# A change to a kernel

A Trainium2 kernel in Tile for eight cores. Each change is traced through the code before it is run; then its result is given, and at the end why.

## The inputs

From the reference program:

~~~python
kernel_name = 'mk_vit_tower_d1_tok_img1024_r4_e47d9e'
~~~

The reference program's inputs, by name, type and shape, before any split over the cores:

~~~text
x: bfloat16 [64, 3, 96, 96]
L0_tok_cls_token: bfloat16 [1, 1, 256]
L0_tok_cls_pos_embedding: bfloat16 [1, 1, 256]
L0_tok_ln1_g: bfloat16 [768]
L0_tok_ln1_b: bfloat16 [768]
L0_tok_W: bfloat16 [768, 256]
L0_tok_bias: bfloat16 [256]
L0_tok_ln2_g: bfloat16 [256]
L0_tok_ln2_b: bfloat16 [256]
L0_attn_Wqkv: bfloat16 [256, 768]
L0_attn_bqkv: bfloat16 [768]
L0_attn_Wout: bfloat16 [256, 256]
L0_attn_bout: bfloat16 [256]
L0_ffn_W1: bfloat16 [1024, 256]
L0_ffn_b1: bfloat16 [1024]
L0_ffn_W2: bfloat16 [256, 1024]
L0_ffn_b2: bfloat16 [256]
~~~

## The kernel

This version passes the check below. Parts that the changes do not touch are left out, as marked.

~~~python
from contextlib import ExitStack
import numpy as np
import ml_dtypes
import concourse.bass as bass
import concourse.tile as tile
from concourse import mybir
from concourse.libnrt import PhysicalAddress
from concourse.replica_groups import get_dma_mask_from_physical
ACT = mybir.ActivationFunctionType
ALU = mybir.AluOpType
AX = mybir.AxisListType
F32 = mybir.dt.float32
BF = mybir.dt.bfloat16
EPS = 1e-5
MAGIC = 12582912.0
B, NT, D, NH = 8, 37, 256, 16
TOK = B * NT
TILES = [(0, 111), (111, 111), (222, 74)]
PAD = 27
def input_shard_spec():
    return {"x": (("core_a", "core_b", "hbm"), None, None, None)}
def _tables():
# ... lines 23 to 27 left out
    pe = np.concatenate([np.sin(xv), np.cos(xv), np.sin(yv), np.cos(yv)], axis=1)
    pe37 = np.concatenate([np.zeros((1, 256)), pe], axis=0)
    inv = 1.0 / (f32(10000.0) ** (np.arange(0, 16, 2, dtype=f32) / f32(16)))
    fr = np.arange(37, dtype=f32)[:, None] * inv[None]
    emb = np.concatenate([fr, fr], axis=1)
# ... lines 33 to 38 left out
    nsel = -(p[:, None] == 1).astype(f32)
    cf = np.concatenate([cosT, sinT, hm, pe111, nsel], axis=1).astype(f32)
# ... lines 41 to 46 left out
    cb = np.concatenate([np.eye(128), rows, cosT, sinT], axis=1).astype(ml_dtypes.bfloat16)
    return cf, cb
def _phys_on_chip(arm, rank):
    want = arm.logical - arm.logical % 8 + rank
    base = arm.pa.phys - arm.pa.phys % 8
    for k in range(8):
        pa = PhysicalAddress.from_phys(base + k, arm.pa.node_id)
        if pa.to_logical() == want:
            return pa
    raise AssertionError
def kernel(tc, ins, outs):
    nc = tc.nc
    pe, ve, act, gp, sp = nc.tensor, nc.vector, nc.scalar, nc.gpsimd, nc.sync
    cf_np, cb_np = _tables()
    cf_d = nc.inline_tensor(cf_np, name="cf_table")
    cb_d = nc.inline_tensor(cb_np, name="cb_table")
    x, out = ins["x"], outs[0]
    A = lambda n: ins[n]
    out_rows = out[:, :, :].rearrange("b n d -> (b n) d")
    with (
        tc.sbuf_pool(name="sb", bufs=1) as sb,
        tc.psum_pool(name="pm", bufs=2) as pm,
        tc.psum_pool(name="pw", bufs=1) as pw,
        ExitStack() as phase,
    ):
        act.preload_act_table_set("natural_log_exp_and_others")
        def S(shape, dt, name):
            return sb.tile(shape, dt, name=name)
        def P(shape, dt=F32):
            return pm.tile(shape, dt, name="mm")
# ... lines 77 to 82 stand in the diff
        g1 = S([128, 2, 3], BF, "g1")
        bl1 = S([128, 2, 3], BF, "bl1")
        cb = S([128, cb_np.shape[1]], BF, "cb")
        cf = S([128, cf_np.shape[1]], F32, "cf")
        xv = x.rearrange("b c (t r) w -> c b t (r w)", r=8)
        onesb = S([128, 512], BF, "onesb")
        ve.memset(onesb[:], 1.0)
        sp.dma_start(out=Wt[:].rearrange("p t c d -> p t (c d)"), in_=A("L0_tok_W").rearrange("(t p c) d -> p t (c d)", p=128, c=3))
        act.dma_start(out=cb[:], in_=cb_d[:, :])
        sp.dma_start(out=X[:, 0, :], in_=xv[0])
        act.dma_start(out=X[:, 1, :], in_=xv[1])
# ... lines 94 to 121 stand in the diff
        cosH, sinH = cb[:, 350:387], cb[:, 387:424]
        cosT, sinT, hm = cf[:, 0:37], cf[:, 37:74], cf[:, 74:82]
        peT = cf[0:111, 82:338]
        nsel = cf[0:2, 338:339]
        ones1 = onesb[0:1, 0:128]
        ones2 = onesb[0:2, 0:111]
        onesc = onesb[:, 0:1]
        epsc = S([128, 1], F32, "epsc")
        ve.memset(epsc[:], EPS)
        XP = TOK + 37
        xT = S([128, 6, XP], BF, "xT")
        xsq = S([128, 6, XP], BF, "xsq")
        ve.memset(xT[:].rearrange("p k (b n) -> p k b n", n=NT)[:, :, :, 0:1], 0.0)
        for t_ in (xT, xsq):
            ve.memset(t_[:, :, TOK:], 0.0)
        aT = S([128, 2, TOK + PAD], BF, "aT")
        qT = S([128, 2, TOK + PAD], BF, "qT")
        kT = S([128, 2, TOK + PAD], BF, "kT")
        for t_ in (aT, qT, kT):
            ve.memset(t_[:, :, TOK:], 0.0)
        km = S([128, 2, 8, TOK + PAD], BF, "km")
# ... lines 143 to 207 stand in the diff
                for j in range(6):
                    pe.matmul(stp[:, k_, i : i + 1], lhsT=t_[:, j, 111 * i : 111 * i + 111], rhs=onesc, start=(j == 0), stop=(j == 5))
        sums = S([111, 3], F32, "sums")
        ve.tensor_copy(out=sums[:], in_=stp[:, 0, :])
        musq = S([111, 3], F32, "musq")
# ... lines 213 to 301 stand in the diff
            Wf = (W1, W2)[w][:].rearrange("p a b -> p (a b)")
            k_ = slice(1024 * half, 1024 * half + 1024)
            ta, tb = TA[w]
            ve.tensor_scalar(out=ta[:], in0=Wf[:, k_], scalar1=TH[w][:, 0:1], scalar2=None, op0=ALU.is_gt)
            ve.tensor_scalar(out=tb[:], in0=Wf[:, k_], scalar1=TH[w][:, 1:2], scalar2=None, op0=ALU.is_lt)
            ve.tensor_tensor(out=TB[w][:, k_], in0=ta[:], in1=tb[:], op=ALU.subtract)
        T1T = S([128, 2, 1024], BF, "T1T")
        T2T = S([128, 8, 256], BF, "T2T")
        t1v = TB[0][:].rearrange("p (a b) -> p a b", a=8)
        t2v = TB[1][:].rearrange("p (a b) -> p a b", a=2)
        def turn1(a0, c):
            ps = P([128, 4, 128], BF)
            for a_ in range(4):
                pe.transpose(ps[:, a_, :], t1v[:, a0 + a_, 128 * c : 128 * c + 128], ident)
            act.copy(T1T[:, c, 128 * a0 : 128 * a0 + 512], ps[:].rearrange("p a b -> p (a b)"))
        def turn2(a_, k0):
            ps = P([128, 4, 128], BF)
# ... lines 319 to 327 stand in the diff
        def qk_mm(which, c):
            col = 256 * which + 128 * c
            r_ = []
            for Wm in (Wqkv, Wrot):
                t_ = pE.tile([128, 512], F32, name="z")[:, 0:TOK]
                for kk in range(2):
                    pe.matmul(t_, lhsT=Wm[:, kk, col : col + 128], rhs=aT[:, kk, 0:TOK], start=(kk == 0), stop=(kk == 1))
                r_.append(t_)
            return r_
        qk = {(w, c): qk_mm(w, c) for w, c in ((1, 0), (1, 1), (0, 0))}
        for c in range(2):
            j = 2 + c
            pq, pr = qk[1, c]
            t1, t2 = S([128, TOK], BF, f"t1{j}"), S([128, TOK], BF, f"t2{j}")
            ve.scalar_tensor_tensor(out=v_(t1[:]), in0=v_(pq), scalar=bqc[:, j : j + 1], in1=cosB, op0=ALU.add, op1=ALU.mult)
            ve.scalar_tensor_tensor(out=v_(t2[:]), in0=v_(pr), scalar=brc[:, j : j + 1], in1=sinB, op0=ALU.add, op1=ALU.mult)
            ve.tensor_tensor(out=kT[:, c, 0:TOK], in0=t1[:], in1=t2[:], op=ALU.add)
        qk[0, 1] = qk_mm(0, 1)
        QB = {}
        for c in range(2):
            for k, (src, bias) in enumerate(zip(qk[0, c], (bqc, brc))):
                QB[c, k] = S([128, TOK], BF, f"qb{c}{k}")
                act.activation(out=QB[c, k][:], in_=src, func=ACT.Identity, bias=bias[:, c : c + 1])
        for v in range(8):
            o_, i_, s_ = km[:, :, v, 0:TOK], kT[:, :, 0:TOK], hm[:, v : v + 1]
            if v in (1, 3, 5):
                act.activation(out=o_, in_=i_, func=ACT.Copy, scale=s_)
            elif v == 7:
                gp.tensor_scalar(out=o_, in0=i_, scalar1=s_, scalar2=1.0, op0=ALU.mult, op1=ALU.mult)
            else:
                ve.tensor_scalar(out=o_, in0=i_, scalar1=s_, scalar2=None, op0=ALU.mult)
        for c in range(2):
            t1, t2 = S([128, TOK], BF, f"t1{c}"), S([128, TOK], BF, f"t2{c}")
# ... lines 361 to 377 stand in the diff
        pA = phase.enter_context(tc.psum_pool(name="pA", bufs=1, reuse_waits="tile"))
        atT = S([128, 2, TOK], BF, "atT")
        NMT, AT, AN = {}, {}, {}
        def score(g):
            for c in range(2):
                Sp = pS.tile([128, 512], F32, name="Sp")
                for i in range(2):
                    b = 2 * g + i
                    pe.matmul(Sp[64 * i : 64 * i + 64, 0:296], lhsT=qT[:, c, NT * b : NT * b + 64], rhs=km[:, c, :, NT * b : NT * b + 37], start=True, stop=True)
                ve.tensor_reduce(out=NM[g][:, 8 * c : 8 * c + 8], in_=Sp[:, 0:296].rearrange("p (h n) -> p h n", n=NT), axis=AX.X, op=ALU.max, negate=True)
        def turn_max(g):
            ps = PW([128, 128], BF)
            pe.transpose(ps[:], NM[g][:], ident)
            NMT[g] = S([128, 128], BF, f"nmT{g}")
            act.copy(NMT[g][:], ps[:])
        def scoreT(g, i):
            b = 2 * g + i
            st = pT.tile([128, 8, NT], F32, name="st")
            for c in range(2):
                for v in range(8):
                    pe.matmul(st[64 * c : 64 * c + 64, v, :], lhsT=sel[:, 8 * c + v, :], rhs=NMT[g][:, 64 * i : 64 * i + 37], start=True, stop=False)
                    pe.matmul(st[64 * c : 64 * c + 37, v, :], lhsT=km[:, c, v, NT * b : NT * b + 37], rhs=qT[:, c, NT * b : NT * b + 37], start=False, stop=True)
            act.activation(out=PT[:, b, 0:296], in_=st[:].rearrange("p h n -> p (h n)"), func=ACT.Exp, scale=0.25)
        def pv(g):
            at = pA.tile([128, 8, 34], F32, name="at")
            for i in range(2):
                b = 2 * g + i
                for v in range(8):
                    pe.matmul(at[64 * i : 64 * i + 64, v, :], lhsT=PT[:, b, NT * v : NT * v + 64], rhs=Vb[:, b, v, :], start=True, stop=True)
            AT[g] = at
        def norm(g):
            atv = AT[g][:].rearrange("p v (c e) -> p c v e", e=17)
            rc = S([128, 2, 8], F32, f"rc{g}")
            ve.reciprocal(out=rc[:].unsqueeze(3), in_=atv[:, :, :, 16:17])
            an = S([128, 2, 8, 16], BF, f"an{g}")
            ve.tensor_tensor(out=an[:], in0=atv[:, :, :, 0:16], in1=rc[:].unsqueeze(3).to_broadcast([128, 2, 8, 16]), op=ALU.mult)
            AN[g] = an
        def turn_out(g):
            ps = PW([128, 2, 128], BF)
            for c in range(2):
                pe.transpose(ps[:, c, :], AN[g][:, c].rearrange("p v e -> p (v e)"), ident)
            act.copy(
# ... lines 420 to 553 stand in the diff
                root = _phys_on_chip(arm, 0)
                if r == 0:
                    cc.wait_entry_barrier(synchronizes=[])
                    total = sum(bin(get_dma_mask_from_physical(_phys_on_chip(arm, s).phys, root.phys)).count("1") for s in range(1, 8))
                    for i in range(3):
                        cc.wait_inc(cc.sems[i], total, acquire=[land[i][:]])
                else:
                    for i in range(3):
                        cc.remote_dma(
                            land[i][:, r - 1, :], O[i][:], remote_sem=cc.sems[i], pid=root.pnc, routing_id=root.rid,
                            dma_engine_mask=get_dma_mask_from_physical(arm.pa.phys, root.phys),
                        )
        for i, (t0, n) in enumerate(TILES):
            dst = out_rows[TOK:, :].rearrange("(r m) d -> m r d", m=TOK)[t0 : t0 + n]
            sp.dma_start(out=dst, in_=land[i][:])
~~~

## The check

Each version is built for the chip and then run in the instruction-level simulator with its race detector on. The run must end, and the outputs must be finite and agree with the reference within bounds. A version can fail by a data race, a semaphore race, a deadlock, NaN or inf, wrong values, a read of memory that it has not written, or a refusal by the build. The simulator fills memory that was never written with NaN and refuses most reads of bytes that still belong to an earlier tile. Tile gives a tile its slot at its first write; tiles of one tag take their slots in the order in which the code first writes them, while other ready work may be reordered; a deadlock over slots is found when the kernel is built.

## Change 1, to the kernel above

~~~diff
--- before.py
+++ after.py
@@ -77,6 +77,9 @@
         def PW(shape, dt=F32):
             return pw.tile(shape, dt, name="pw")
         pE = phase.enter_context(tc.psum_pool(name="pE", bufs=5))
+        ET = mybir.EngineType
+        man = ExitStack()
+        man.enter_context(tc.manual_schedule(engines={ET.PE, ET.DVE, ET.Activation, ET.Pool}))
         X = S([96, 3, 768], BF, "X")
         Xr = S([96, 3, 6, 128], BF, "Xr")
         Wt = S([128, 2, 3, 256], BF, "Wt")
@@ -94,28 +97,30 @@
         sp.dma_start(out=X[:, 2, :], in_=xv[2])
         gp.dma_start(out=g1[:], in_=A("L0_tok_ln1_g").rearrange("(t p c) -> p t c", p=128, c=3))
         gp.dma_start(out=bl1[:], in_=A("L0_tok_ln1_b").rearrange("(t p c) -> p t c", p=128, c=3))
-        vecs = {}
-        for n in ("L0_tok_bias", "L0_tok_ln2_g", "L0_attn_bout", "L0_ffn_b2"):
-            vecs[n] = S([1, 256], BF, "v" + n)
-            gp.dma_start(out=vecs[n][:], in_=A(n).rearrange("(o d) -> o d", o=1))
         v3 = S([3, 256], BF, "v3")
+        vecs = {n: S([1, 256], BF, "v" + n) for n in ("L0_tok_bias", "L0_tok_ln2_g", "L0_attn_bout", "L0_ffn_b2")}
+        bq6 = S([6, 128], BF, "bq6")
+        b1r = S([2, 1024], BF, "b1r")
+        Wqkv = S([128, 2, 768], BF, "Wqkv")
+        Wout = S([128, 2, 256], BF, "Wout")
+        W1 = S([128, 8, 256], BF, "W1")
+        W2 = S([128, 2, 1024], BF, "W2")
+        row = lambda n: A(n).rearrange("(o d) -> o d", o=1)
+        act.dma_start(out=vecs["L0_tok_bias"][:], in_=row("L0_tok_bias"))
+        sp.dma_start(out=vecs["L0_tok_ln2_g"][:], in_=row("L0_tok_ln2_g"))
         gp.dma_start(out=v3[0:1, :], in_=A("L0_tok_cls_token").rearrange("a o d -> (a o) d"))
         gp.dma_start(out=v3[1:2, :], in_=A("L0_tok_cls_pos_embedding").rearrange("a o d -> (a o) d"))
-        gp.dma_start(out=v3[2:3, :], in_=A("L0_tok_ln2_b").rearrange("(o d) -> o d", o=1))
-        bq6 = S([6, 128], BF, "bq6")
+        gp.dma_start(out=v3[2:3, :], in_=row("L0_tok_ln2_b"))
         gp.dma_start(out=bq6[:], in_=A("L0_attn_bqkv").rearrange("(o d) -> o d", d=128))
-        b1r = S([2, 1024], BF, "b1r")
+        act.dma_start(out=cf[:], in_=cf_d[:, :])
+        sp.dma_start(out=Wqkv[:], in_=A("L0_attn_Wqkv").rearrange("(c p) d -> p c d", p=128))
+        sp.dma_start(out=Wout[:], in_=A("L0_attn_Wout").rearrange("(c p) d -> p c d", p=128))
+        gp.dma_start(out=vecs["L0_attn_bout"][:], in_=row("L0_attn_bout"))
+        gp.dma_start(out=vecs["L0_ffn_b2"][:], in_=row("L0_ffn_b2"))
+        sp.dma_start(out=W1[:], in_=A("L0_ffn_W1").rearrange("(c p) d -> p c d", p=128))
+        sp.dma_start(out=W2[:], in_=A("L0_ffn_W2").rearrange("(c p) d -> p c d", p=128))
         for o_ in range(2):
-            act.dma_start(out=b1r[o_ : o_ + 1, :], in_=A("L0_ffn_b1").rearrange("(o d) -> o d", o=1))
-        act.dma_start(out=cf[:], in_=cf_d[:, :])
-        Wqkv = S([128, 2, 768], BF, "Wqkv")
-        sp.dma_start(out=Wqkv[:], in_=A("L0_attn_Wqkv").rearrange("(c p) d -> p c d", p=128))
-        Wout = S([128, 2, 256], BF, "Wout")
-        sp.dma_start(out=Wout[:], in_=A("L0_attn_Wout").rearrange("(c p) d -> p c d", p=128))
-        W1 = S([128, 8, 256], BF, "W1")
-        sp.dma_start(out=W1[:], in_=A("L0_ffn_W1").rearrange("(c p) d -> p c d", p=128))
-        W2 = S([128, 2, 1024], BF, "W2")
-        sp.dma_start(out=W2[:], in_=A("L0_ffn_W2").rearrange("(c p) d -> p c d", p=128))
+            sp.dma_start(out=b1r[o_ : o_ + 1, :], in_=row("L0_ffn_b1"))
         ident = cb[:, 0:128]
         sel3 = cb[0:3, 128:239]
         selp = cb[0:1, 239:350]
@@ -143,65 +148,66 @@
         ve.memset(km[:, :, :, TOK:], 0.0)
         onesF = S([128, 128], F32, "onesF")
         ve.memset(onesF[:], 1.0)
-        NM = []
-        for g in range(4):
-            nm = S([128, 128], BF, f"nm{g}")
+        NM = [S([128, 128], BF, f"nm{g}") for g in range(4)]
+        for nm in NM:
             ve.memset(nm[:], 0.0)
-            NM.append(nm)
+        F16 = mybir.dt.float16
+        m1536 = S([128, 1], F32, "m1536")
+        ve.memset(m1536[:], -1536.0)
         Wrot = S([128, 2, 512], BF, "Wrot")
         wv_ = Wqkv[:, :, 0:512].rearrange("p c (h d two) -> p c h d two", d=8, two=2)
         wr_ = Wrot[:].rearrange("p c (h two d) -> p c h two d", d=8, two=2)
+        br4 = S([4, 128], BF, "br4")
+        b4 = bq6[0:4, :].rearrange("p (h d two) -> p h d two", d=8, two=2)
+        r4 = br4[:].rearrange("p (h two d) -> p h two d", d=8, two=2)
+        sel = S([128, 16, 64], BF, "sel")
+        Vb = S([128, B, 8, 34], BF, "Vb")
+        PT = S([128, B, 8 * NT + PAD], BF, "PT")
+        ident16 = S([128, 128], F16, "ident16")
+        gp.memset(sel[:], 0.0)
+        gp.tensor_copy(out=sel[:, :, 0:NT], in_=ident[:, 0:16].unsqueeze(2).to_broadcast([128, 16, NT]))
+        gp.tensor_scalar(out=r4[:, :, 0, :], in0=b4[:, :, :, 1], scalar1=-1.0, scalar2=1.0, op0=ALU.mult, op1=ALU.mult)
+        gp.tensor_copy(out=r4[:, :, 1, :], in_=b4[:, :, :, 0])
         for c in range(2):
             gp.tensor_scalar(out=wr_[:, c, :, 0, :], in0=wv_[:, c, :, :, 1], scalar1=-1.0, scalar2=1.0, op0=ALU.mult, op1=ALU.mult)
             gp.tensor_copy(out=wr_[:, c, :, 1, :], in_=wv_[:, c, :, :, 0])
-        br4 = S([4, 128], BF, "br4")
-        b4 = bq6[0:4, :].rearrange("p (h d two) -> p h d two", d=8, two=2)
-        r4 = br4[:].rearrange("p (h two d) -> p h two d", d=8, two=2)
-        gp.tensor_scalar(out=r4[:, :, 0, :], in0=b4[:, :, :, 1], scalar1=-1.0, scalar2=1.0, op0=ALU.mult, op1=ALU.mult)
-        gp.tensor_copy(out=r4[:, :, 1, :], in_=b4[:, :, :, 0])
-        sel = S([128, 16, 64], BF, "sel")
-        gp.memset(sel[:], 0.0)
-        gp.tensor_copy(out=sel[:, :, 0:NT], in_=ident[:, 0:16].unsqueeze(2).to_broadcast([128, 16, NT]))
-        Vb = S([128, B, 8, 34], BF, "Vb")
         gp.memset(Vb[:], 0.0)
         for hh in range(2):
             gp.memset(Vb[64 * hh : 64 * hh + 37, :, :, 17 * hh + 16 : 17 * hh + 17], 1.0)
-        PT = S([128, B, 8 * NT + PAD], BF, "PT")
         gp.memset(PT[:, :, 8 * NT :], 1.0)
-        F16 = mybir.dt.float16
-        ident16 = S([128, 128], F16, "ident16")
         gp.tensor_copy(out=ident16[:], in_=ident)
-        m1536 = S([128, 1], F32, "m1536")
-        ve.memset(m1536[:], -1536.0)
-        mhalf = S([111, 1], F32, "mhalf")
-        ve.memset(mhalf[:], -0.5)
-        def warm(k):
-            w_ = pE.tile([128, 512], F32, name="z")
+        def warm(w_, k):
             for _ in range(k):
                 pe.matmul(w_[:], lhsT=onesb[:, 0:128], rhs=onesb[:], start=True, stop=True)
-        warm(7)
+        warm(pE.tile([128, 512], F32, name="z"), 6)
         csp = PW([128, 256])
         for j in range(6):
             pe.matmul(csp[:], lhsT=g1[:, j % 2, j // 2 : j // 2 + 1].to_broadcast([128, 128]), rhs=Wt[:, j % 2, j // 2, :], start=(j == 0), stop=(j == 5))
         gU, gW = S([128, 6, 256], BF, "gU"), S([128, 6, 256], BF, "gW")
-        for j in range(6):
-            ve.tensor_scalar(out=gU[:, j, :], in0=Wt[:, j % 2, j // 2, :], scalar1=g1[:, j % 2, j // 2 : j // 2 + 1], scalar2=None, op0=ALU.mult)
         CSn = S([128, 256], BF, "CSn")
         act.activation(out=CSn[:], in_=csp[:], func=ACT.Copy, scale=-1.0 / 768.0)
+        for c, js in enumerate(((0, 1, 2), (3, 4), (5,))):
+            for j in js:
+                ve.tensor_scalar(out=gU[:, j, :], in0=Wt[:, j % 2, j // 2, :], scalar1=g1[:, j % 2, j // 2 : j // 2 + 1], scalar2=None, op0=ALU.mult)
+            ve.tensor_copy(out=Xr[:, c].rearrange("p w (r e) -> p w r e", r=8), in_=X[:, c, :].rearrange("p (r w e) -> p w r e", r=8, w=6))
+        zps = []
         for c in range(3):
-            ve.tensor_copy(out=Xr[:, c].rearrange("p w (r e) -> p w r e", r=8), in_=X[:, c, :].rearrange("p (r w e) -> p w r e", r=8, w=6))
-            ps = P([128, 6, 96], BF)
+            ps = pE.tile([128, 6, 96], BF, name="z") if c == 2 else P([128, 6, 96], BF)
             for w in range(6):
                 pe.transpose(ps[:, w, :], Xr[:, c, w], ident[0:96, 0:96])
             src = ps[:].rearrange("p w (b h t) -> p t b h w", b=8, h=6)
-            for t in range(2):
-                dst = xT[:, 2 * c + t, 0:TOK].rearrange("p (b n) -> p b n", n=NT)[:, :, 1:].rearrange("p b (h w) -> p b h w", h=6)
-                if t:
-                    ve.tensor_copy(out=dst, in_=src[:, t])
-                else:
-                    act.copy(dst, src[:, t])
+            dst = [xT[:, 2 * c + t, 0:TOK].rearrange("p (b n) -> p b n", n=NT)[:, :, 1:].rearrange("p b (h w) -> p b h w", h=6) for t in range(2)]
+            act.copy(dst[0], src[:, 0])
             ve.tensor_tensor(out=gW[:, 2 * c : 2 * c + 2, :], in0=gU[:, 2 * c : 2 * c + 2, :], in1=CSn[:].unsqueeze(1).to_broadcast([128, 2, 256]), op=ALU.add)
-            ve.tensor_tensor(out=xsq[:, 2 * c : 2 * c + 2, 0:TOK], in0=xT[:, 2 * c : 2 * c + 2, 0:TOK], in1=xT[:, 2 * c : 2 * c + 2, 0:TOK], op=ALU.mult)
+            ve.tensor_copy(out=dst[1], in_=src[:, 1])
+        for c in range(3):
+            act.activation(out=xsq[:, 2 * c, 0:TOK], in_=xT[:, 2 * c, 0:TOK], func=ACT.Square)
+            ve.tensor_tensor(out=xsq[:, 2 * c + 1, 0:TOK], in0=xT[:, 2 * c + 1, 0:TOK], in1=xT[:, 2 * c + 1, 0:TOK], op=ALU.mult)
+        zps = [pE.tile([128, 512], F32, name="z") for _ in range(3)]
+        for c in range(3):
+            for i, (t0, n) in enumerate(TILES):
+                for j in (2 * c, 2 * c + 1):
+                    pe.matmul(zps[i][0:n, 0:256], lhsT=xT[:, j, t0 : t0 + n], rhs=gW[:, j, :], start=(j == 0), stop=(j == 5))
         stp = P([111, 2, 3])
         for k_, t_ in enumerate((xT, xsq)):
             for i in range(3):
@@ -213,89 +219,129 @@
         ve.scalar_tensor_tensor(out=musq[:], in0=sums[:], scalar=1.0 / 768.0**2, in1=sums[:], op0=ALU.mult, op1=ALU.mult)
         var1 = S([111, 3], F32, "var1")
         ve.scalar_tensor_tensor(out=var1[:], in0=stp[:, 1, :], scalar=1.0 / 768.0, in1=musq[:], op0=ALU.mult, op1=ALU.subtract)
-        lnv = S([111, 3], F32, "lnv")
-        act.activation(out=lnv[:], in_=var1[:], func=ACT.Ln, bias=epsc[0:111, :])
-        sd = S([111, 3], F32, "sd")
-        act.activation(out=sd[:], in_=lnv[:], func=ACT.Exp, scale=0.5)
-        e2 = S([111, 3], F32, "e2")
-        ve.tensor_scalar(out=e2[:], in0=var1[:], scalar1=EPS, scalar2=EPS * EPS, op0=ALU.mult, op1=ALU.add)
         bw = PW([128, 256])
         for j in range(6):
             pe.matmul(bw[:], lhsT=bl1[:, j % 2, j // 2 : j // 2 + 1].to_broadcast([128, 128]), rhs=Wt[:, j % 2, j // 2, :], start=(j == 0), stop=False)
         pe.matmul(bw[:], lhsT=ones1, rhs=vecs["L0_tok_bias"][:], start=False, stop=True)
         bW = S([128, 256], F32, "bW")
         act.copy(bW[:], bw[:])
-        g2p = PW([111, 256])
+        lnv = S([111, 3], F32, "lnv")
+        act.activation(out=lnv[:], in_=var1[:], func=ACT.Ln, bias=epsc[0:111, :])
+        sd = S([111, 3], F32, "sd")
+        act.activation(out=sd[:], in_=lnv[:], func=ACT.Exp, scale=0.5)
+        g2p = P([111, 256])
         pe.matmul(g2p[:], lhsT=selp, rhs=vecs["L0_tok_ln2_g"][:], start=True, stop=True)
         G2 = S([111, 256], F32, "G2")
         act.copy(G2[:], g2p[:])
         adp = PW([111, 256])
         pe.matmul(adp[:], lhsT=sel3, rhs=v3[:], start=True, stop=True)
         ADD = S([111, 256], F32, "ADD")
-        ve.tensor_tensor(out=ADD[:], in0=adp[:], in1=peT, op=ALU.add)
+        e2 = S([111, 3], F32, "e2")
         bqc, brc = S([128, 6], F32, "bqc"), S([128, 4], F32, "brc")
-        for src, dst, n in ((bq6, bqc, 6), (br4, brc, 4)):
-            ps = PW([128, 8], BF)
-            pe.transpose(ps[:, 0:n], src[:], ident[0:n, 0:n])
-            ve.tensor_copy(out=dst[:], in_=ps[:, 0:n])
-        def rsqrt(out_, var, bias, n, w, tag, sc=-0.5):
-            l = S([128, w], F32, "ln" + tag)
+        bvb = S([128, 2], BF, "bvb")
+        BO, B2 = S([111, 256], F32, "BO"), S([111, 256], F32, "B2")
+        def rsqrt(out_, var, bias, n, tag):
+            l = S([128, 1], F32, "ln" + tag)
             act.activation(out=l[0:n, :], in_=var, func=ACT.Ln, bias=bias)
-            act.activation(out=out_, in_=l[0:n, :], func=ACT.Exp, scale=sc)
+            act.activation(out=out_, in_=l[0:n, :], func=ACT.Exp, scale=-0.5)
         def stats(src, n, tag):
             st = S([128, 6], F32, "st" + tag)
             ve.bn_stats(out=st[0:n, :], in_=src)
             mv = S([128, 2], F32, "mv" + tag)
             ve.bn_aggr(out=mv[0:n, :], in_=st[0:n, :])
             return mv
-        HB = []
-        for i, (t0, n) in enumerate(TILES):
-            zp = pE.tile([128, 512], F32, name="z")
-            for j in range(6):
-                pe.matmul(zp[0:n, 0:256], lhsT=xT[:, j, t0 : t0 + n], rhs=gW[:, j, :], start=(j == 0), stop=(j == 5))
-            zs = S([111, 256], F32, f"zs{i}")
-            ve.scalar_tensor_tensor(out=zs[0:n, :], in0=bW[0:n, :], scalar=sd[0:n, i : i + 1], in1=zp[0:n, 0:256], op0=ALU.mult, op1=ALU.add)
-            mv = stats(zs[0:n, :], n, f"b{i}")
-            r2 = S([111, 1], F32, f"r2{i}")
-            rsqrt(r2[0:n, :], mv[0:n, 1:2], e2[0:n, i : i + 1], n, 1, f"b{i}")
-            u = S([111, 256], F32, f"u{i}")
-            ve.scalar_tensor_tensor(out=u[0:n, :], in0=zs[0:n, :], scalar=mv[0:n, 0:1], in1=G2[0:n, :], op0=ALU.subtract, op1=ALU.mult)
-            h = S([111, 256], F32, f"h{i}")
-            ve.scalar_tensor_tensor(out=h[0:n, :], in0=u[0:n, :], scalar=r2[0:n, :], in1=ADD[0:n, :], op0=ALU.mult, op1=ALU.add)
-            HB.append(h)
-            mv = stats(h[0:n, :], n, f"c{i}")
-            r3 = S([111, 1], F32, f"r3{i}")
-            rsqrt(r3[0:n, :], mv[0:n, 1:2], epsc[0:n, :], n, 1, f"c{i}")
-            a = S([111, 256], BF, f"a{i}")
-            ve.tensor_scalar(out=a[0:n, :], in0=h[0:n, :], scalar1=mv[0:n, 0:1], scalar2=r3[0:n, :], op0=ALU.subtract, op1=ALU.mult)
+        TN = [n for _, n in TILES]
+        tl = lambda w, dt, nm: [S([111, w], dt, f"{nm}{i}") for i in range(3)]
+        ZS, U, H, AA, R2, R3, HB = tl(256, F32, "zs"), tl(256, F32, "u"), tl(256, F32, "h"), tl(256, BF, "a"), tl(1, F32, "r2"), tl(1, F32, "r3"), tl(256, F32, "hb")
+        MV2, MV3 = {}, {}
+        def f_zs(i):
+            n = TN[i]
+            ve.scalar_tensor_tensor(out=ZS[i][0:n, :], in0=bW[0:n, :], scalar=sd[0:n, i : i + 1], in1=zps[i][0:n, 0:256], op0=ALU.mult, op1=ALU.add)
+        def f_s2(i):
+            n = TN[i]
+            MV2[i] = stats(ZS[i][0:n, :], n, f"b{i}")
+            rsqrt(R2[i][0:n, :], MV2[i][0:n, 1:2], e2[0:n, i : i + 1], n, f"b{i}")
+        def f_u(i):
+            n = TN[i]
+            ve.scalar_tensor_tensor(out=U[i][0:n, :], in0=ZS[i][0:n, :], scalar=MV2[i][0:n, 0:1], in1=G2[0:n, :], op0=ALU.subtract, op1=ALU.mult)
+        def f_h(i):
+            n = TN[i]
+            ve.scalar_tensor_tensor(out=H[i][0:n, :], in0=U[i][0:n, :], scalar=R2[i][0:n, :], in1=ADD[0:n, :], op0=ALU.mult, op1=ALU.add)
+        def f_hb(i):
+            n = TN[i]
+            gp.tensor_tensor(out=HB[i][0:n, :], in0=H[i][0:n, :], in1=BO[0:n, :], op=ALU.add)
+        def f_s3(i):
+            n = TN[i]
+            MV3[i] = stats(H[i][0:n, :], n, f"c{i}")
+            rsqrt(R3[i][0:n, :], MV3[i][0:n, 1:2], epsc[0:n, :], n, f"c{i}")
+        def f_a(i):
+            t0, n = TILES[i]
+            ve.tensor_scalar(out=AA[i][0:n, :], in0=H[i][0:n, :], scalar1=MV3[i][0:n, 0:1], scalar2=R3[i][0:n, :], op0=ALU.subtract, op1=ALU.mult)
+        def f_t(i):
+            t0, n = TILES[i]
             ps = P([128, 2, 112], BF)
             for c in range(2):
-                pe.transpose(ps[:, c, 0:n], a[0:n, 128 * c : 128 * c + 128], ident[0:n, 0:n])
+                pe.transpose(ps[:, c, 0:n], AA[i][0:n, 128 * c : 128 * c + 128], ident[0:n, 0:n])
             act.copy(aT[:, :, t0 : t0 + n], ps[:, :, 0:n])
-        WS, TH = [], []
-        for tag, W in (("1", W1), ("2", W2)):
-            Wf = W[:].rearrange("p a b -> p (a b)")
-            junk = S([128, 2048], BF, "junk" + tag)
-            ab = S([128, 4], F32, "ab" + tag)
-            tp = PW([128, 1])
-            for k in range(4):
-                act.activation(out=junk[:, 512 * k : 512 * k + 512], in_=Wf[:, 512 * k : 512 * k + 512], func=ACT.Abs, accum_out=ab[:, k : k + 1])
-                pe.matmul(tp[:], lhsT=onesF[:], rhs=ab[:, k : k + 1], start=(k == 0), stop=(k == 3))
-            ws = S([128, 1], F32, "ws" + tag)
-            ve.tensor_scalar(out=ws[:], in0=tp[:], scalar1=1.0 / 262144.0, scalar2=EPS, op0=ALU.mult, op1=ALU.max)
-            th = S([128, 2], F32, "th" + tag)
-            ve.tensor_scalar(out=th[:, 0:1], in0=ws[:], scalar1=0.5, scalar2=None, op0=ALU.mult)
-            ve.tensor_scalar(out=th[:, 1:2], in0=ws[:], scalar1=-0.5, scalar2=None, op0=ALU.mult)
-            WS.append(ws)
-            TH.append(th)
+        AB = [S([128, 4], F32, f"ab{w}") for w in range(2)]
+        WS, TH = [S([128, 1], F32, f"ws{w}") for w in range(2)], [S([128, 2], F32, f"th{w}") for w in range(2)]
+        junk = S([128, 2048], BF, "junk")
+        def w_abs(w, k):
+            Wf = (W1, W2)[w][:].rearrange("p a b -> p (a b)")[:, 512 * k : 512 * k + 512]
+            act.activation(out=junk[:, 512 * k : 512 * k + 512], in_=Wf, func=ACT.Abs, accum_out=AB[w][:, k : k + 1])
+        def w_thr(w):
+            tp = PW([128, 4])
+            pe.matmul(tp[:], lhsT=onesF[:], rhs=AB[w][:], start=True, stop=True)
+            sm = S([128, 1], F32, f"sm{w}")
+            ve.tensor_reduce(out=sm[:], in_=tp[:], axis=AX.X, op=ALU.add)
+            ve.tensor_scalar(out=WS[w][:], in0=sm[:], scalar1=1.0 / 262144.0, scalar2=EPS, op0=ALU.mult, op1=ALU.max)
+            ve.tensor_scalar(out=TH[w][:, 0:1], in0=WS[w][:], scalar1=0.5, scalar2=None, op0=ALU.mult)
+            ve.tensor_scalar(out=TH[w][:, 1:2], in0=WS[w][:], scalar1=-0.5, scalar2=None, op0=ALU.mult)
         ws1, ws2 = WS
-        rws = S([2, 1], F32, "rws")
-        ve.reciprocal(out=rws[:], in_=ws1[0:2, :])
-        b1f, b1h, b1t, b1p = S([2, 1024], F32, "b1f"), S([2, 1024], BF, "b1h"), S([2, 1024], F32, "b1t"), S([2, 1024], BF, "b1p")
-        gp.tensor_scalar(out=b1f[:], in0=b1r[:], scalar1=rws[:], scalar2=1.0, op0=ALU.mult, op1=ALU.mult)
-        gp.tensor_copy(out=b1h[:], in_=b1f[:])
-        gp.tensor_tensor(out=b1t[:], in0=b1h[:], in1=nsel.to_broadcast([2, 1024]), op=ALU.mult)
-        gp.tensor_tensor(out=b1p[:], in0=b1f[:], in1=b1t[:], op=ALU.add)
+        f_zs(0)
+        f_zs(1)
+        ve.tensor_scalar(out=e2[:], in0=var1[:], scalar1=EPS, scalar2=EPS * EPS, op0=ALU.mult, op1=ALU.add)
+        f_s2(0)
+        f_s2(1)
+        f_u(0)
+        f_zs(2)
+        ve.tensor_tensor(out=ADD[:], in0=adp[:], in1=peT, op=ALU.add)
+        w_abs(0, 0)
+        for src, dst, n in ((bq6, bqc, 6), (br4, brc, 4)):
+            ps = PW([128, 8], BF)
+            pe.transpose(ps[:, 0:n], src[:], ident[0:n, 0:n])
+            ve.tensor_copy(out=dst[:], in_=ps[:, 0:n])
+        ve.tensor_copy(out=bvb[:], in_=bqc[:, 4:6])
+        bop = PW([111, 256])
+        for c in range(2):
+            pe.matmul(bop[:], lhsT=bvb[:, c : c + 1].to_broadcast([128, 111]), rhs=Wout[:, c, :], start=(c == 0), stop=False)
+        pe.matmul(bop[:], lhsT=ones1[:, 0:111], rhs=vecs["L0_attn_bout"][:], start=False, stop=True)
+        f_h(0)
+        f_u(1)
+        f_s2(2)
+        act.copy(BO[:], bop[:])
+        f_s3(0)
+        f_h(1)
+        b2p = PW([111, 256])
+        pe.matmul(b2p[:], lhsT=ones1[:, 0:111], rhs=vecs["L0_ffn_b2"][:], start=True, stop=True)
+        act.copy(B2[:], b2p[:])
+        f_u(2)
+        f_s3(1)
+        wz = pE.tile([128, 512], F32, name="z")
+        warm(wz, 16)
+        f_a(0)
+        f_t(0)
+        w_abs(0, 1)
+        f_h(2)
+        f_a(1)
+        f_s3(2)
+        warm(wz, 4)
+        f_t(1)
+        f_a(2)
+        warm(wz, 4)
+        f_t(2)
+        for i in range(3):
+            f_hb(i)
         TB = [S([128, 2048], BF, "T" + tag) for tag in "12"]
         TA = [[S([128, 1024], BF, f"t{q_}{tag}") for q_ in "ab"] for tag in "12"]
         def compare(w, half):
@@ -319,9 +365,6 @@
             for k in range(4):
                 pe.transpose(ps[:, k, :], t2v[:, a_, 128 * (k0 + k) : 128 * (k0 + k) + 128], ident)
             act.copy(T2T[:, k0 : k0 + 4, 128 * a_ : 128 * a_ + 128], ps[:])
-        man = ExitStack()
-        ET = mybir.EngineType
-        man.enter_context(tc.manual_schedule(engines={ET.PE, ET.DVE, ET.Activation}))
         cosB, sinB = (t_.unsqueeze(1).to_broadcast([128, B, NT]) for t_ in (cosT, sinT))
         cosHB, sinHB = (t_.unsqueeze(1).to_broadcast([128, B, NT]) for t_ in (cosH, sinH))
         v_ = lambda T: T.rearrange("p (b n) -> p b n", n=NT)
@@ -361,17 +404,19 @@
             ve.tensor_tensor(out=v_(t1[:]), in0=v_(QB[c, 0][:]), in1=cosHB, op=ALU.mult)
             ve.tensor_tensor(out=v_(t2[:]), in0=v_(QB[c, 1][:]), in1=sinHB, op=ALU.mult)
             ve.tensor_tensor(out=qT[:, c, 0:TOK], in0=t1[:], in1=t2[:], op=ALU.add)
-        for b0 in (0, 4):
+        def v_mm(b0):
             vp = P([128, 4, 128])
             for b in range(b0, b0 + 4):
                 for hh in range(2):
                     for kk in range(2):
                         pe.matmul(vp[64 * hh : 64 * hh + 37, b - b0, :], lhsT=aT[:, kk, NT * b : NT * b + 37], rhs=Wqkv[:, kk, 512 + 128 * hh : 640 + 128 * hh], start=(kk == 0), stop=(kk == 1))
-            for hh in range(2):
-                act.copy(
-                    Vb[64 * hh : 64 * hh + 37, b0 : b0 + 4, :, 17 * hh : 17 * hh + 16],
-                    vp[64 * hh : 64 * hh + 37].rearrange("p b (h d) -> p b h d", d=16),
-                )
+            return vp
+        def v_copy(vp, b0, hh):
+            act.copy(
+                Vb[64 * hh : 64 * hh + 37, b0 : b0 + 4, :, 17 * hh : 17 * hh + 16],
+                vp[64 * hh : 64 * hh + 37].rearrange("p b (h d) -> p b h d", d=16),
+            )
+        vps = [v_mm(0), v_mm(4)]
         phase.close()
         pS = phase.enter_context(tc.psum_pool(name="pS", bufs=2, reuse_waits="tile"))
         pT = phase.enter_context(tc.psum_pool(name="pT", bufs=2, reuse_waits="tile"))
@@ -420,134 +465,223 @@
                 atT[:, :, 74 * g : 74 * g + 74].rearrange("p c (i n) -> p c i n", n=NT),
                 ps[:].rearrange("p c (i n) -> p c i n", i=2)[:, :, :, 0:37],
             )
+        xqT = S([128, 2, TOK], BF, "xqT")
+        H2, H2B, XN, XR, XQ, AM, R4 = tl(256, F32, "h2_"), tl(256, F32, "h2b"), tl(256, F32, "xn"), tl(256, F32, "xr"), tl(256, BF, "xq"), tl(4, F32, "am"), tl(1, F32, "r4")
+        OP, MV4 = {}, {}
+        def proj(i):
+            t0, n = TILES[i]
+            op = (PW if i == 2 else P)([111, 256])
+            for c in range(2):
+                pe.matmul(op[0:n, :], lhsT=atT[:, c, t0 : t0 + n], rhs=Wout[:, c, :], start=(c == 0), stop=(c == 1))
+            OP[i] = op
+        def a_h(i):
+            n = TN[i]
+            ve.tensor_tensor(out=H2[i][0:n, :], in0=OP[i][0:n, :], in1=HB[i][0:n, :], op=ALU.add)
+            gp.tensor_tensor(out=H2B[i][0:n, :], in0=H2[i][0:n, :], in1=B2[0:n, :], op=ALU.add)
+        def a_s(i):
+            n = TN[i]
+            MV4[i] = stats(H2[i][0:n, :], n, f"d{i}")
+            rsqrt(R4[i][0:n, :], MV4[i][0:n, 1:2], epsc[0:n, :], n, f"d{i}")
+        def a_n(i):
+            n = TN[i]
+            am, xn = AM[i], XN[i]
+            ve.tensor_scalar(out=xn[0:n, :], in0=H2[i][0:n, :], scalar1=MV4[i][0:n, 0:1], scalar2=R4[i][0:n, :], op0=ALU.subtract, op1=ALU.mult)
+            ve.tensor_reduce(out=am[0:n, 0:1], in_=xn[0:n, :], axis=AX.X, op=ALU.max, apply_absolute_value=True)
+        def a_m(i):
+            n = TN[i]
+            am = AM[i]
+            ve.tensor_scalar(out=am[0:n, 1:2], in0=am[0:n, 0:1], scalar1=EPS, scalar2=1.0 / 127.0, op0=ALU.max, op1=ALU.mult)
+        def a_r(i):
+            n = TN[i]
+            ve.reciprocal(out=AM[i][0:n, 2:3], in_=AM[i][0:n, 1:2])
+        def a_q1(i):
+            n = TN[i]
+            ve.tensor_scalar(out=XR[i][0:n, :], in0=XN[i][0:n, :], scalar1=AM[i][0:n, 2:3], scalar2=MAGIC, op0=ALU.mult, op1=ALU.add)
+        def a_q2(i):
+            n = TN[i]
+            ve.tensor_scalar(out=XQ[i][0:n, :], in0=XR[i][0:n, :], scalar1=MAGIC, scalar2=AM[i][0:n, 1:2], op0=ALU.subtract, op1=ALU.mult)
         score(0)
         score(1)
         turn_max(0)
+        turn_max(1)
+        w_abs(0, 2)
         scoreT(0, 0)
+        w_abs(0, 3)
         scoreT(0, 1)
-        turn_max(1)
+        for hh in range(2):
+            v_copy(vps[0], 0, hh)
         score(2)
+        w_thr(0)
+        rws = S([2, 1], F32, "rws")
+        ve.reciprocal(out=rws[:], in_=ws1[0:2, :])
+        b1f, b1h, b1t, b1p = S([2, 1024], F32, "b1f"), S([2, 1024], BF, "b1h"), S([2, 1024], F32, "b1t"), S([2, 1024], BF, "b1p")
+        gp.tensor_scalar(out=b1f[:], in0=b1r[:], scalar1=rws[:], scalar2=1.0, op0=ALU.mult, op1=ALU.mult)
+        gp.tensor_copy(out=b1h[:], in_=b1f[:])
+        gp.tensor_tensor(out=b1t[:], in0=b1h[:], in1=nsel.to_broadcast([2, 1024]), op=ALU.mult)
+        gp.tensor_tensor(out=b1p[:], in0=b1f[:], in1=b1t[:], op=ALU.add)
         compare(0, 0)
         scoreT(1, 0)
         pv(0)
+        turn_max(2)
+        scoreT(1, 1)
+        for hh in range(2):
+            v_copy(vps[1], 4, hh)
         norm(0)
-        scoreT(1, 1)
-        turn_max(2)
         score(3)
+        compare(0, 1)
+        w_abs(1, 0)
+        w_abs(1, 1)
+        turn_out(0)
+        pv(1)
+        turn_max(3)
+        norm(1)
+        scoreT(2, 0)
+        w_abs(1, 2)
         turn1(0, 0)
         turn1(0, 1)
-        pv(1)
-        norm(1)
-        compare(0, 1)
-        turn_out(0)
-        scoreT(2, 0)
         scoreT(2, 1)
-        turn_max(3)
+        w_abs(1, 3)
+        turn_out(1)
+        proj(0)
+        w_thr(1)
+        pv(2)
+        a_h(0)
+        compare(1, 0)
+        scoreT(3, 0)
+        a_s(0)
         turn1(4, 0)
         turn1(4, 1)
-        compare(1, 0)
-        pv(2)
         norm(2)
-        turn_out(1)
-        scoreT(3, 0)
         scoreT(3, 1)
+        turn_out(2)
+        proj(1)
         compare(1, 1)
+        pv(3)
+        a_n(0)
+        a_h(1)
+        a_m(0)
+        norm(3)
+        a_s(1)
         turn2(0, 0)
         turn2(0, 4)
-        pv(3)
-        norm(3)
-        turn_out(2)
-        turn2(1, 0)
-        turn2(1, 4)
+        a_r(0)
         turn_out(3)
-        man.close()
-        bvb = S([128, 2], BF, "bvb")
-        ve.tensor_copy(out=bvb[:], in_=bqc[:, 4:6])
-        bop = PW([111, 256])
-        for c in range(2):
-            pe.matmul(bop[:], lhsT=bvb[:, c : c + 1].to_broadcast([128, 111]), rhs=Wout[:, c, :], start=(c == 0), stop=False)
-        pe.matmul(bop[:], lhsT=ones1[:, 0:111], rhs=vecs["L0_attn_bout"][:], start=False, stop=True)
-        BO = S([111, 256], F32, "BO")
-        act.copy(BO[:], bop[:])
-        b2p = PW([111, 256])
-        pe.matmul(b2p[:], lhsT=ones1[:, 0:111], rhs=vecs["L0_ffn_b2"][:], start=True, stop=True)
-        B2 = S([111, 256], F32, "B2")
-        act.copy(B2[:], b2p[:])
-        HBO = []
-        for i, (t0, n) in enumerate(TILES):
-            hb = S([111, 256], F32, f"hb{i}")
-            gp.tensor_tensor(out=hb[0:n, :], in0=HB[i][0:n, :], in1=BO[0:n, :], op=ALU.add)
-            HBO.append(hb)
-        OP = []
-        for i, (t0, n) in enumerate(TILES):
-            op = (PW if i == 2 else P)([111, 256])
-            for c in range(2):
-                pe.matmul(op[0:n, :], lhsT=atT[:, c, t0 : t0 + n], rhs=Wout[:, c, :], start=(c == 0), stop=(c == 1))
-            OP.append(op)
+        a_q1(0)
+        proj(2)
+        a_q2(0)
+        a_h(2)
+        a_n(1)
+        a_s(2)
+        a_m(1)
+        act.preload_act_table_set("gelu_and_others")
+        a_r(1)
         phase.close()
         pF = phase.enter_context(tc.psum_pool(name="pF", bufs=2, reuse_waits="tile"))
         pG = phase.enter_context(tc.psum_pool(name="pG", bufs=1, reuse_waits="tile"))
-        xqT = S([128, 2, TOK], BF, "xqT")
-        H2B = []
-        for i, (t0, n) in enumerate(TILES):
-            h2 = S([111, 256], F32, f"h2{i}")
-            ve.tensor_tensor(out=h2[0:n, :], in0=OP[i][0:n, :], in1=HBO[i][0:n, :], op=ALU.add)
-            h2b = S([111, 256], F32, f"h2b{i}")
-            gp.tensor_tensor(out=h2b[0:n, :], in0=h2[0:n, :], in1=B2[0:n, :], op=ALU.add)
-            H2B.append(h2b)
-            mv = stats(h2[0:n, :], n, f"d{i}")
-            r = S([111, 1], F32, f"r4{i}")
-            ve_ = S([111, 1], F32, f"ve{i}")
-            ve.tensor_scalar(out=ve_[0:n, :], in0=mv[0:n, 1:2], scalar1=EPS, scalar2=None, op0=ALU.add)
-            gp.tensor_tensor(out=r[0:n, :], in0=ve_[0:n, :], in1=mhalf[0:n, :], op=ALU.pow)
-            xn = S([111, 256], F32, f"xn{i}")
-            ve.tensor_scalar(out=xn[0:n, :], in0=h2[0:n, :], scalar1=mv[0:n, 0:1], scalar2=r[0:n, :], op0=ALU.subtract, op1=ALU.mult)
-            am = S([111, 4], F32, f"am{i}")
-            ve.tensor_reduce(out=am[0:n, 0:1], in_=xn[0:n, :], axis=AX.X, op=ALU.max, apply_absolute_value=True)
-            ve.tensor_scalar(out=am[0:n, 1:2], in0=am[0:n, 0:1], scalar1=EPS, scalar2=1.0 / 127.0, op0=ALU.max, op1=ALU.mult)
-            ve.reciprocal(out=am[0:n, 2:3], in_=am[0:n, 1:2])
-            xr = S([111, 256], F32, f"xr{i}")
-            ve.tensor_scalar(out=xr[0:n, :], in0=xn[0:n, :], scalar1=am[0:n, 2:3], scalar2=MAGIC, op0=ALU.mult, op1=ALU.add)
-            xq = S([111, 256], BF, f"xq{i}")
-            ve.tensor_scalar(out=xq[0:n, :], in0=xr[0:n, :], scalar1=MAGIC, scalar2=am[0:n, 1:2], op0=ALU.subtract, op1=ALU.mult)
+        def a_t(i):
+            t0, n = TILES[i]
             ps = pG.tile([128, 2, 112], BF, name="xt")
             for c in range(2):
-                pe.transpose(ps[:, c, 0:n], xq[0:n, 128 * c : 128 * c + 128], ident[0:n, 0:n])
+                pe.transpose(ps[:, c, 0:n], XQ[i][0:n, 128 * c : 128 * c + 128], ident[0:n, 0:n])
             act.copy(xqT[:, :, t0 : t0 + n], ps[:, :, 0:n])
-        land = [S([n, 7, 256], BF, f"land{i}") for i, (t0, n) in enumerate(TILES)]
-        for l in land:
-            gp.memset(l[:], 0.0)
-        O = []
-        for i, (t0, n) in enumerate(TILES):
-            g = S([111, 1024], BF, f"g{i}")
-            gs = S([111, 6], F32, f"gs{i}")
-            for k in range(2):
-                cols = slice(512 * k, 512 * k + 512)
-                ps = pF.tile([111, 512], F32, name="f1")
-                for c in range(2):
-                    pe.matmul(ps[0:n, :], lhsT=xqT[:, c, t0 : t0 + n], rhs=T1T[:, c, cols], start=(c == 0), stop=False)
-                pe.matmul(ps[0:n, :], lhsT=ones2[:, 0:n], rhs=b1p[:, cols], start=False, stop=True)
-                act.activation(out=g[0:n, cols], in_=ps[0:n, :], func=ACT.Gelu, scale=ws1[0:n, :])
-                ve.tensor_reduce(out=gs[0:n, k : k + 1], in_=g[0:n, cols], axis=AX.X, op=ALU.max, apply_absolute_value=True)
-            ve.tensor_scalar(out=gs[0:n, 2:3], in0=gs[0:n, 0:1], scalar1=gs[0:n, 1:2], scalar2=EPS, op0=ALU.max, op1=ALU.max)
-            ve.tensor_scalar(out=gs[0:n, 3:4], in0=gs[0:n, 2:3], scalar1=1.0 / 127.0, scalar2=None, op0=ALU.mult)
+        G, GS, GQ, GQT, GT, FP, O = tl(1024, BF, "g"), tl(6, F32, "gs"), tl(1024, F16, "gq"), [S([128, 8, 112], BF, f"gqT{i}") for i in range(3)], {}, {}, [S([n, 256], BF, f"o{i}") for i, (_, n) in enumerate(TILES)]
+        def b_f1(i, k):
+            t0, n = TILES[i]
+            cols = slice(512 * k, 512 * k + 512)
+            ps = pF.tile([111, 512], F32, name="f1")
+            pe.matmul(ps[0:n, :], lhsT=ones2[:, 0:n], rhs=b1p[:, cols], start=True, stop=False)
+            for c in range(2):
+                pe.matmul(ps[0:n, :], lhsT=xqT[:, c, t0 : t0 + n], rhs=T1T[:, c, cols], start=False, stop=(c == 1))
+            act.activation(out=G[i][0:n, cols], in_=ps[0:n, :], func=ACT.Gelu, scale=ws1[0:n, :])
+        def b_red(i, k):
+            n = TN[i]
+            gs = GS[i]
+            ve.tensor_reduce(out=gs[0:n, k : k + 1], in_=G[i][0:n, 512 * k : 512 * k + 512], axis=AX.X, op=ALU.max, apply_absolute_value=True)
+            if k == 0:
+                ve.tensor_scalar(out=gs[0:n, 2:3], in0=gs[0:n, 0:1], scalar1=EPS, scalar2=None, op0=ALU.max)
+        def b_s1(i):
+            n = TN[i]
+            gs = GS[i]
+            ve.tensor_scalar(out=gs[0:n, 3:4], in0=gs[0:n, 1:2], scalar1=gs[0:n, 2:3], scalar2=1.0 / 127.0, op0=ALU.max, op1=ALU.mult)
+        def b_s2(i):
+            n = TN[i]
+            gs = GS[i]
             ve.reciprocal(out=gs[0:n, 4:5], in_=gs[0:n, 3:4])
-            ve.tensor_scalar(out=gs[0:n, 5:6], in0=gs[0:n, 3:4], scalar1=ws2[0:n, :], scalar2=None, op0=ALU.mult)
-            gq = S([111, 1024], F16, f"gq{i}")
-            ve.tensor_scalar(out=gq[0:n, :], in0=g[0:n, :], scalar1=gs[0:n, 4:5], scalar2=1536.0, op0=ALU.mult, op1=ALU.add)
+        def b_q(i):
+            n = TN[i]
+            ve.tensor_scalar(out=GQ[i][0:n, :], in0=G[i][0:n, :], scalar1=GS[i][0:n, 4:5], scalar2=1536.0, op0=ALU.mult, op1=ALU.add)
+        def b_t(i):
+            n = TN[i]
             tp = pG.tile([128, 8, 112], F16, name="gt")
             for hc in range(8):
-                pe.transpose(tp[:, hc, 0:n], gq[0:n, 128 * hc : 128 * hc + 128], ident16[0:n, 0:n])
-            gqT = S([128, 8, 112], BF, f"gqT{i}")
-            act.activation(out=gqT[:, 0:4, 0:n], in_=tp[:, 0:4, 0:n], func=ACT.Identity, bias=m1536[:])
-            ve.tensor_scalar(out=gqT[:, 4:8, 0:n], in0=tp[:, 4:8, 0:n], scalar1=1536.0, scalar2=None, op0=ALU.subtract)
-            fp = pG.tile([111, 256], F32, name="fp")
+                pe.transpose(tp[:, hc, 0:n], GQ[i][0:n, 128 * hc : 128 * hc + 128], ident16[0:n, 0:n])
+            GT[i] = tp
+        def b_e(i):
+            n = TN[i]
+            act.activation(out=GQT[i][:, 0:4, 0:n], in_=GT[i][:, 0:4, 0:n], func=ACT.Identity, bias=m1536[:])
+            ve.tensor_scalar(out=GQT[i][:, 4:8, 0:n], in0=GT[i][:, 4:8, 0:n], scalar1=1536.0, scalar2=None, op0=ALU.subtract)
+        def b_s3(i):
+            n = TN[i]
+            ve.tensor_scalar(out=GS[i][0:n, 5:6], in0=GS[i][0:n, 3:4], scalar1=ws2[0:n, :], scalar2=None, op0=ALU.mult)
+        def b_f2(i):
+            n = TN[i]
+            FP[i] = pG.tile([111, 256], F32, name="fp")
             for hc in range(8):
-                pe.matmul(fp[0:n, :], lhsT=gqT[:, hc, 0:n], rhs=T2T[:, hc, :], start=(hc == 0), stop=(hc == 7))
-            o = S([n, 256], BF, f"o{i}")
-            ve.scalar_tensor_tensor(out=o[:], in0=fp[0:n, :], scalar=gs[0:n, 5:6], in1=H2B[i][0:n, :], op0=ALU.mult, op1=ALU.add)
-            O.append(o)
-            act.dma_start(out=out_rows[t0 : t0 + n, :], in_=o[:])
+                pe.matmul(FP[i][0:n, :], lhsT=GQT[i][:, hc, 0:n], rhs=T2T[:, hc, :], start=(hc == 0), stop=(hc == 7))
+        def b_o(i):
+            t0, n = TILES[i]
+            ve.scalar_tensor_tensor(out=O[i][:], in0=FP[i][0:n, :], scalar=GS[i][0:n, 5:6], in1=H2B[i][0:n, :], op0=ALU.mult, op1=ALU.add)
+            sp.dma_start(out=out_rows[t0 : t0 + n, :], in_=O[i][:])
+        a_t(0)
+        a_q1(1)
+        turn2(1, 0)
+        turn2(1, 4)
+        a_q2(1)
+        b_f1(0, 0)
+        a_n(2)
+        b_f1(0, 1)
+        a_m(2)
+        a_t(1)
+        a_r(2)
+        a_q1(2)
+        b_red(0, 0)
+        a_q2(2)
+        b_f1(1, 0)
+        b_red(0, 1)
+        b_f1(1, 1)
+        b_s1(0)
+        a_t(2)
+        b_s2(0)
+        b_red(1, 0)
+        b_q(0)
+        b_f1(2, 0)
+        b_red(1, 1)
+        b_t(0)
+        b_s1(1)
+        b_s3(0)
+        b_s2(1)
+        b_e(0)
+        b_f1(2, 1)
+        b_f2(0)
+        b_q(1)
+        b_red(2, 0)
+        b_t(1)
+        b_o(0)
+        b_e(1)
+        b_red(2, 1)
+        b_f2(1)
+        b_s1(2)
+        b_s3(1)
+        b_s2(2)
+        b_q(2)
+        b_t(2)
+        b_o(1)
+        b_s3(2)
+        b_e(2)
+        b_f2(2)
+        b_o(2)
+        man.close()
+        land = [S([n, 7, 256], BF, f"land{i}") for i, (t0, n) in enumerate(TILES)]
         with tc.collective(replica_groups=[list(range(8))], shared_outs=[l[:] for l in land], sems=3) as cc:
             for arm in tc.SwitchCoreId([mybir.EngineType.Pool], n=128):
                 r = arm.logical % 8
~~~

### Trace

1. Hunks in order.
   - `manual_schedule` opens early, and Pool joins PE, DVE and Activation.
   - Weight and vector loads are regrouped over the queues.
   - The Pool preparation is reordered and `mhalf` removed.
   - Tag `z` now also serves the `c == 2` transpose, three `zps` and `wz`. `g2p` moves from `pw` to `mm`.
   - The LN chain is cut into `f_*` functions, and weight scaling into `w_abs`/`w_thr`.
   - `v_mm` and `v_copy` are separated.
   - Attention is interleaved with `proj`/`a_*`, and a Gelu table preload is added.
   - The FFN becomes `a_t` and `b_*` functions on tags `f1`, `xt`, `gt`, `fp`.
   - Output DMAs move to `sp`. The `land` memset is removed.

2. Does tag `z` (5 slots) deadlock under fixed order? The first writes are warm z0, `c == 2` transpose z1, `zps` z2 to z4, `wz` z5, and the `qk` tiles z6 to z13. z0 has no reader, so z5 can take its slot. z6 follows z1, which `act.copy(dst[0]...)` and `ve.tensor_copy(out=dst[1]...)` read early. z7 to z9 follow `f_zs(0..2)`. z10 follows `wz`. z11 needs z6 released, and its DVE reader stands later in the code. That reader waits only on PE's z6 and z7, the SBUF biases, and earlier DVE work, none of it behind z11. There is no cycle.

3. Tag `mm` (2 slots): transposes c=0 and c=1, `stp`, `g2p`, `f_t(0..2)`, `vps[0]`, `vps[1]`, then `turn1(0,0)`. Both `vps` tiles are held until `v_copy(vps[0], 0, hh)` and `v_copy(vps[1], 4, hh)`. Both calls are in the code before `turn1(0, 0)`. Then `proj(0)` holds a slot until `a_h(0)`, which precedes `turn1(4, 0)`. `proj(1)` is freed by `a_h(1)`, which precedes `turn2(0, 0)`. Every reader stands before the allocation that needs its slot.

4. Tag `pw` (1 slot): `csp` is read by `CSn`, `bw` by `bW`, `adp` by the `ADD` line, which precedes the two bias transposes. `bop` is written before `f_h(0)`, and `act.copy(BO[:], bop[:])` precedes `b2p`. `turn_max`, `w_thr`, `turn_out` and `proj(2)` likewise have their readers before the next `PW` write. This order is serial.

5. Tags `st`, `Sp` and `at`. `at` has one slot: pv(0), norm(0), pv(1), norm(1), pv(2), norm(2), pv(3), norm(3). The order is kept. `st` and `Sp` have two slots each, and each tile is read inside its own function.

6. FFN tags. `gt`: `b_t(0)`, `b_e(0)`, `b_t(1)`, `b_e(1)`, `b_t(2)`. `fp`: `b_f2(0)`, `b_o(0)`, `b_f2(1)`, `b_o(1)`, `b_f2(2)`. `xt` is copied at once. `f1` has two slots, each freed by its Gelu. DVE reaches `b_o(0)` after `b_q(1)` and `b_red(2, 0)`; neither waits on `b_f2(1)`.

7. Are operands written before their first read under fixed order?
   - `e2` is computed before `f_s2(0)`, `ADD` before `f_h(0)`, and `BO` before the `f_hb` loop.
   - `proj(0)` reads `atT` columns 0 to 110, which `turn_out(0)` and `turn_out(1)` cover (0 to 147). `proj(1)` reads 111 to 221, covered by `turn_out(1)` and `(2)`. `proj(2)` reads 222 to 295, after `turn_out(3)`.
   - `pv(2)` reads batches 4 and 5, after `v_copy(vps[1]...)`.
   - `b_f2(0)` reads all of `T2T`, after `turn2(1, 0)` and `turn2(1, 4)`.
   - `gs` column 2 is set in `b_red(i, 0)`, before each `b_s1(i)`.
   - `a_n(1)` and `a_n(2)` come after `a_s(1)` and `a_s(2)`.

8. Accumulation. `zps[i]` accumulates across the `c` loop with `start=(j == 0)`. Three groups are open at once. The Trainium skill's PSUM page says that `first_mm` clears a whole bank on the quadrants written, so two groups open at once in one bank and quadrant that both use `first_mm` would break. Each `z` tile is [128, 512] fp32, 2048 bytes, a bank of its own. `b_f1` now starts with the bias matmul, covering all 512 columns and n rows, so the sum is the same.

9. Tag collisions. `G` uses names `g0` to `g2`, and `g1` is also the gain tile. The gain's last readers are `csp` and `gU`, long before `b_f1(1, 0)`, so the shared slot passes on cleanly. `hb`, `h2_` and `h2b` differ. `junk` is shared by all `w_abs` calls but only ACT writes it, and nothing reads it.

10. Numerics and operands. `R4` by Ln and Exp with scale -0.5 replaces the `pow`: (var + EPS) to the power -0.5 either way. All Ln and Exp uses precede `preload_act_table_set("gelu_and_others")`. New Pool operands (`H`, `BO`, `H2`, `B2`) are in SBUF. Space: `junk` shrinks from two tiles to one and the new names are small, so no sum is needed.

11. The removed block is `gp.memset(l[:], 0.0)` for `land`. Who writes those bytes now? Only `cc.remote_dma(land[i][:, r - 1, :], O[i][:], ... pid=root.pnc ...)`, and `pid` sends all seven to the root, rank 0. For rank 0, r-1 runs 0 to 6, so all seven slices arrive before `cc.wait_inc(cc.sems[i], total, acquire=[land[i][:]])` passes. Rank 0 is fully written.

12. And ranks 1 to 7? Their arm only sends; nothing arrives in their own `land`. The closing loop stands outside `SwitchCoreId`: `sp.dma_start(out=dst, in_=land[i][:])` with no test on `r`. So seven cores read three tiles, for example [111, 7, 256] bf16, that nobody has written locally. Earlier the memset made these zeros. Now the bytes are the simulator's NaN fill, and the DMA copies them into `out_rows[TOK:, :]`, an output. Does any line close it? No later write covers those rows on those cores. One mitigation is possible: those rows were zeros on ranks 1 to 7 before, so they cannot have been compared with the reference there. Whether those cores' outputs are tested for finiteness is not shown.

13. Weighing. Slot order, accumulation and operands close. The one open access is the final `land` DMA on ranks 1 to 7, certain on every schedule: never-written bytes go into an output as NaN. The forecast is a failure through NaN in an output, with room for a pass if only rank 0's output is examined. Classing it as an unwritten read is the near alternative; the copy itself is a plain move, so NaN in the output is the likelier report.

Verdict before the run: it produces NaN or inf (chance of passing: 45 in 100).

### Result

The version read memory that it had not written, or went out of bounds.

~~~text
concourse.bass_interp.WorkerFailure: Worker process crashed during simulation: 6 (exit code 1)
Worker 6 raised RuntimeError: Attempt to read data for sbuf tensor land0_1350 (id: 193) accessed memory that's uninitialized
~~~

## Trying a fix

Step 12 names this fault: `land0_1350` is `land[0]`, and worker 6 is a core other than the root, whose arm only sends. The closing `sp.dma_start(out=dst, in_=land[i][:])` reads bytes that lost their only local writer with the removed memset. All three `land` tiles need it back.

~~~diff
--- before.py
+++ after.py
@@ -579,4 +579,7 @@
         pF = phase.enter_context(tc.psum_pool(name="pF", bufs=2, reuse_waits="tile"))
         pG = phase.enter_context(tc.psum_pool(name="pG", bufs=1, reuse_waits="tile"))
+        land = [S([n, 7, 256], BF, f"land{i}") for i, (t0, n) in enumerate(TILES)]
+        for l in land:
+            gp.memset(l[:], 0.0)
         def a_t(i):
             t0, n = TILES[i]
@@ -682,5 +685,4 @@
         b_o(2)
         man.close()
-        land = [S([n, 7, 256], BF, f"land{i}") for i, (t0, n) in enumerate(TILES)]
         with tc.collective(replica_groups=[list(range(8))], shared_outs=[l[:] for l in land], sems=3) as cc:
             for arm in tc.SwitchCoreId([mybir.EngineType.Pool], n=128):
~~~

Every core now writes all of `land` before the collective and the closing copies; the seven senders output zeros as in the passing kernel. The memsets stand last in Pool's fixed order, after the `H2B` adds and ahead of the FFN, and wait on no later work. `shared_outs` covers them as before, and the space total is unchanged. The failed run reached the tail on worker 6, but a race or wrong values on another core could still have been hidden. Chance of passing: 88 in 100.

The patched version passed the check.

The pass confirms that the missing memset was the fault, in the simulator only, since the patched version was not run on a chip. The patch cures it: every core's `land` holds defined bytes before the closing copy. Of the change, only the removal of the memset and the later allocation of `land` are given up. The two hunks, the early allocation with its memset and the removal of the late allocation, ran together. The printed lines show no other place to mend.

## Why change 1 failed

The deciding rule comes from the message: bytes of an SBUF tile that were never written may as a rule not be read by a plain DMA copy. `cc.wait_inc` writes nothing. Before the change the memset on each core protected these lines. A chip would presumably copy leftover SBUF bytes into `out_rows[TOK:, :]` of the non-root cores. Whether anything uses those rows is not printed; the patched version leaves zeros there.

The trace in hindsight. The access was found, but the kind of failure forecast was wrong. Step 12 decided the case: seven cores read `land` that nobody wrote locally. Its words "the DMA copies them into `out_rows[TOK:, :]`" are false for this run, since the read itself was refused. Step 13 then calls "NaN in the output" the likelier report, and names the reported kind only as "the near alternative". Step 11 errs in "before `cc.wait_inc(cc.sems[i], total, acquire=[land[i][:]])` passes": that call executes nothing here, and this core's later accesses to `land` wait. Step 12's doubt about finiteness tests is moot. Three statements are loose, without effect on the verdict. Step 1 counts the three `zps` as new on tag `z`, but the old `zp` tiles had that tag already. Step 8 says that each `z` tile is [128, 512] fp32, but the `c == 2` transpose tile on that tag is [128, 6, 96] in bf16; the three `zps` tiles are as it says. Step 10 calls `H`, `BO`, `H2` and `B2` new Pool operands, but the removed `gp.tensor_tensor` lines already read the same values on Pool.

To carry over. When a memset of a landing buffer in SBUF is removed in a multi-core kernel, list for each rank who writes its local copy, and check that every read outside the per-rank arms finds written bytes; an uncovered read by a plain DMA copy is refused as such before any NaN appears in an output.
